# Finer-grained tail of the last FFN chunk: evacuation, final transposes, residual add and output store split across engines

A Trainium2 kernel in raw Bass, reviewed for correctness before it was run.

## The reference

~~~python
import numpy as np
import jax
import jax.numpy as jnp
def _softmax(x, axis=-1):
    return jax.nn.softmax(x, axis=axis)
def _gelu(x):
    return jax.nn.gelu(x, approximate=True)
def _silu(x):
    return jax.nn.silu(x)
def _sigmoid(x):
    return jax.nn.sigmoid(x)
def _layernorm(x, axis=-1, eps=1e-05):
    m = jnp.mean(x, axis=axis, keepdims=True)
    v = jnp.var(x, axis=axis, keepdims=True)
    return (x - m) / jnp.sqrt(v + eps)
def _scatter_add(tgt, idx, src, axis=0):
    return tgt.at[idx].add(src)
def _segment_sum(src, seg, n):
    return jax.ops.segment_sum(src, seg, n)
kernel_name = 'mk_flamingo_gated_d1_seqx_r4_4a05f3'
def setup_inputs(seed: int=0):
    np.random.seed(seed)
    _w = jnp.asarray
    def _rec_inputs():
        import jax
        import jax.numpy as jnp
        _rk = jax.random.key(seed)
        x = -0.0002928 + 1 * jax.random.normal(jax.random.fold_in(_rk, 1), (16, 100, 256), jnp.float32)
        _lenS = 100 - jax.random.randint(jax.random.fold_in(_rk, 7), (16,), 0, max(1, 100 // 4) + 1, jnp.int32)
        _lenS2 = 361 - jax.random.randint(jax.random.fold_in(_rk, 8), (16,), 0, max(1, 361 // 4) + 1, jnp.int32)
        _ctx_1024P = jax.random.normal(jax.random.fold_in(_rk, 11), (16, 16, 256), jnp.float32)
        _ctx_1024c = jax.random.dirichlet(jax.random.fold_in(_rk, 511), 0.3 * jnp.ones((16,), jnp.float32), (16, 361))
        _ctx_1024t = jnp.einsum('bsk,bkd->bsd', _ctx_1024c, _ctx_1024P)
        _ctx_1024t = _ctx_1024t * jax.lax.rsqrt(jnp.mean(jnp.square(_ctx_1024t)) + 1e-12) * 0.953939
        ctx_1024 = -1.39393e-06 + 0.999914 * (_ctx_1024t + 0.3 * jax.random.normal(jax.random.fold_in(_rk, 611), (16, 361, 256), jnp.float32))
        _g = jax.random.normal(jax.random.fold_in(_rk, 9001), (2, 1), jnp.float32)
        _g = jnp.sign(_g) * jnp.maximum(jnp.abs(_g), 1.0) + (_g == 0) * 1.0
        g_xattn = _g[0]
        g_ffn = _g[1]
        return (x, ctx_1024, g_xattn, g_ffn)
    x, ctx_1024, g_xattn, g_ffn = _rec_inputs()
    def _L0_xattn_setup():
        import jax, jax.numpy as jnp
        import numpy as np
        D_MODEL = 256
        N_HEADS = 16
        D_HEAD = D_MODEL // N_HEADS
        key = jax.random.key(seed)
        ks = jax.random.split(key, 11)
        B, T = (2, 512)
        s = 1.0 / np.sqrt(D_MODEL)
        return {'query': jax.random.normal(ks[0], (B, T, D_MODEL), dtype=jnp.float32), 'key': jax.random.normal(ks[1], (B, T, D_MODEL), dtype=jnp.float32), 'value': jax.random.normal(ks[2], (B, T, D_MODEL), dtype=jnp.float32), 'Wq': jax.random.normal(ks[3], (D_MODEL, D_MODEL), dtype=jnp.float32) * s, 'bq': jnp.zeros((D_MODEL,), dtype=jnp.float32), 'Wk': jax.random.normal(ks[4], (D_MODEL, D_MODEL), dtype=jnp.float32) * s, 'bk': jnp.zeros((D_MODEL,), dtype=jnp.float32), 'Wv': jax.random.normal(ks[5], (D_MODEL, D_MODEL), dtype=jnp.float32) * s, 'bv': jnp.zeros((D_MODEL,), dtype=jnp.float32), 'Wh': jax.random.normal(ks[6], (D_MODEL, D_MODEL), dtype=jnp.float32) * s, 'bh': jnp.zeros((D_MODEL,), dtype=jnp.float32)}
    _L0_xattn_all = _L0_xattn_setup()
    _L0_xattn_in = {k: v for k, v in _L0_xattn_all.items() if k in ('Wq', 'bq', 'Wk', 'bk', 'Wv', 'bv', 'Wh', 'bh')}
    del _L0_xattn_all
    def _L0_ffn_setup():
        import jax, jax.numpy as jnp
        import numpy as np
        B, S, D, F, E, R, K = (1, 128, 256, 1024, 8, 16, 2)
        SCALING = 32.0 / 16.0
        EPS = 1e-06
        def _forward(x, norm_w, w1, w3, w2, gate_w, a1, b1, a3, b3, a2, b2):
            Bq, Sq, Dq = x.shape
            nx = x * jax.lax.rsqrt(jnp.mean(x * x, axis=-1, keepdims=True) + EPS) * norm_w
            t = nx.reshape(-1, Dq)
            probs = jax.nn.softmax(t @ gate_w.T, axis=-1)
            topw, topi = jax.lax.top_k(probs, K)
            topw = topw / jnp.sum(topw, axis=-1, keepdims=True)
            weights = jnp.sum(jax.nn.one_hot(topi, E, dtype=t.dtype) * topw[..., None], axis=1)
            base1 = t @ w1.T
            base3 = t @ w3.T
            h1 = base1[None] + SCALING * jnp.einsum('etr,efr->etf', jnp.einsum('td,erd->etr', t, a1), b1)
            h3 = base3[None] + SCALING * jnp.einsum('etr,efr->etf', jnp.einsum('td,erd->etr', t, a3), b3)
            act = jax.nn.silu(h1) * h3
            out_e = jnp.einsum('etf,df->etd', act, w2) + SCALING * jnp.einsum('etr,edr->etd', jnp.einsum('etf,erf->etr', act, a2), b2)
            out = jnp.einsum('te,etd->td', weights, out_e)
            return out.reshape(Bq, Sq, Dq)
        key = jax.random.key(seed)
        ks = jax.random.split(key, 12)
        w = lambda k, shape: jax.random.normal(k, shape, dtype=jnp.float32) * 0.02
        return {'x': jax.random.normal(ks[0], (B, S, D), dtype=jnp.float32), 'norm_w': jnp.ones((D,), jnp.float32), 'w1': w(ks[1], (F, D)), 'w3': w(ks[2], (F, D)), 'w2': w(ks[3], (D, F)), 'gate_w': w(ks[4], (E, D)), 'a1': w(ks[5], (E, R, D)), 'b1': w(ks[6], (E, F, R)), 'a3': w(ks[7], (E, R, D)), 'b3': w(ks[8], (E, F, R)), 'a2': w(ks[9], (E, R, F)), 'b2': w(ks[10], (E, D, R))}
    _L0_ffn_all = _L0_ffn_setup()
    _L0_ffn_in = {k: v for k, v in _L0_ffn_all.items() if k in ('norm_w', 'w1', 'w3', 'w2', 'gate_w', 'a1', 'b1', 'a3', 'b3', 'a2', 'b2')}
    del _L0_ffn_all
    return {'x': x, 'ctx_1024': ctx_1024, 'g_xattn': g_xattn, 'g_ffn': g_ffn, 'L0_xattn_Wq': _L0_xattn_in['Wq'], 'L0_xattn_bq': _L0_xattn_in['bq'], 'L0_xattn_Wk': _L0_xattn_in['Wk'], 'L0_xattn_bk': _L0_xattn_in['bk'], 'L0_xattn_Wv': _L0_xattn_in['Wv'], 'L0_xattn_bv': _L0_xattn_in['bv'], 'L0_xattn_Wh': _L0_xattn_in['Wh'], 'L0_xattn_bh': _L0_xattn_in['bh'], 'L0_ffn_norm_w': _L0_ffn_in['norm_w'], 'L0_ffn_w1': _L0_ffn_in['w1'], 'L0_ffn_w3': _L0_ffn_in['w3'], 'L0_ffn_w2': _L0_ffn_in['w2'], 'L0_ffn_gate_w': _L0_ffn_in['gate_w'], 'L0_ffn_a1': _L0_ffn_in['a1'], 'L0_ffn_b1': _L0_ffn_in['b1'], 'L0_ffn_a3': _L0_ffn_in['a3'], 'L0_ffn_b3': _L0_ffn_in['b3'], 'L0_ffn_a2': _L0_ffn_in['a2'], 'L0_ffn_b2': _L0_ffn_in['b2']}
def reference(x, ctx_1024, g_xattn, g_ffn, L0_xattn_Wq, L0_xattn_bq, L0_xattn_Wk, L0_xattn_bk, L0_xattn_Wv, L0_xattn_bv, L0_xattn_Wh, L0_xattn_bh, L0_ffn_norm_w, L0_ffn_w1, L0_ffn_w3, L0_ffn_w2, L0_ffn_gate_w, L0_ffn_a1, L0_ffn_b1, L0_ffn_a3, L0_ffn_b3, L0_ffn_a2, L0_ffn_b2):
    import jax
    import jax.numpy as jnp
    def _L0_xattn_ref(query, key, value, Wq, bq, Wk, bk, Wv, bv, Wh, bh):
        import jax, jax.numpy as jnp
        import numpy as np
        D_MODEL = 256
        N_HEADS = 16
        D_HEAD = D_MODEL // N_HEADS
        B, T_src, _ = query.shape
        T_dst = key.shape[1]
        Q = query @ Wq.T + bq
        K = key @ Wk.T + bk
        V = value @ Wv.T + bv
        Q = Q.reshape(B, T_src, N_HEADS, D_HEAD).transpose(0, 2, 1, 3)
        K = K.reshape(B, T_dst, N_HEADS, D_HEAD).transpose(0, 2, 1, 3)
        V = V.reshape(B, T_dst, N_HEADS, D_HEAD).transpose(0, 2, 1, 3)
        dot = jnp.einsum('bhsd,bhtd->bhst', Q, K) / np.sqrt(D_HEAD)
        scores = jax.nn.softmax(dot, axis=-1)
        out = jnp.einsum('bhst,bhtd->bhsd', scores, V)
        out = out.reshape(B, T_src, D_MODEL)
        return out @ Wh.T + bh
    def _L0_ffn_ref(x, norm_w, w1, w3, w2, gate_w, a1, b1, a3, b3, a2, b2):
        import jax, jax.numpy as jnp
        import numpy as np
        B, S, D, F, E, R, K = (1, 128, 256, 1024, 8, 16, 2)
        SCALING = 32.0 / 16.0
        EPS = 1e-06
        def _forward(x, norm_w, w1, w3, w2, gate_w, a1, b1, a3, b3, a2, b2):
            Bq, Sq, Dq = x.shape
            nx = x * jax.lax.rsqrt(jnp.mean(x * x, axis=-1, keepdims=True) + EPS) * norm_w
            t = nx.reshape(-1, Dq)
            probs = jax.nn.softmax(t @ gate_w.T, axis=-1)
            topw, topi = jax.lax.top_k(probs, K)
            topw = topw / jnp.sum(topw, axis=-1, keepdims=True)
            weights = jnp.sum(jax.nn.one_hot(topi, E, dtype=t.dtype) * topw[..., None], axis=1)
            base1 = t @ w1.T
            base3 = t @ w3.T
            h1 = base1[None] + SCALING * jnp.einsum('etr,efr->etf', jnp.einsum('td,erd->etr', t, a1), b1)
            h3 = base3[None] + SCALING * jnp.einsum('etr,efr->etf', jnp.einsum('td,erd->etr', t, a3), b3)
            act = jax.nn.silu(h1) * h3
            out_e = jnp.einsum('etf,df->etd', act, w2) + SCALING * jnp.einsum('etr,edr->etd', jnp.einsum('etf,erf->etr', act, a2), b2)
            out = jnp.einsum('te,etd->td', weights, out_e)
            return out.reshape(Bq, Sq, Dq)
        return _forward(x, norm_w, w1, w3, w2, gate_w, a1, b1, a3, b3, a2, b2)
    x = x + jnp.tanh(g_xattn[0]) * _L0_xattn_ref(_layernorm(x, axis=-1), ctx_1024, ctx_1024, L0_xattn_Wq, L0_xattn_bq, L0_xattn_Wk, L0_xattn_bk, L0_xattn_Wv, L0_xattn_bv, L0_xattn_Wh, L0_xattn_bh)
    x = x + jnp.tanh(g_ffn[0]) * _L0_ffn_ref(_layernorm(x, axis=-1), L0_ffn_norm_w, L0_ffn_w1, L0_ffn_w3, L0_ffn_w2, L0_ffn_gate_w, L0_ffn_a1, L0_ffn_b1, L0_ffn_a3, L0_ffn_b3, L0_ffn_a2, L0_ffn_b2)
    return x
_drawn_inputs = setup_inputs
def setup_inputs(seed=0):
    import zlib
    import numpy as np
    out = dict(_drawn_inputs(seed))
    spreads = {'L0_xattn_bq': (0.0, 0.494),
     'L0_xattn_bk': (0.0, 0.8),
     'L0_xattn_bv': (0.0, 0.1),
     'L0_xattn_bh': (0.0, 0.1),
     'L0_ffn_norm_w': (1.0, 0.6)}
    factors = {'L0_ffn_gate_w': 8.0,
     'L0_ffn_a1': 8.0,
     'L0_ffn_b1': 8.0,
     'L0_ffn_a3': 8.0,
     'L0_ffn_b3': 8.0,
     'L0_ffn_a2': 8.0,
     'L0_ffn_b2': 8.0}
    for name, (base, spread) in spreads.items():
        noise = np.random.default_rng([zlib.crc32(name.encode()), seed]).standard_normal(out[name].shape)
        drawn = base * np.exp(spread * noise) if base else spread * noise
        out[name] = jnp.asarray(drawn.astype(out[name].dtype))
    for name, factor in factors.items():
        out[name] = (out[name] * factor).astype(out[name].dtype)
    return out
~~~

## The kernel before

This version passed the check below.

Parts that the change does not touch are left out, as marked.

~~~python
from contextlib import ExitStack
import concourse.bass as bass
from concourse import mybir
ALU = mybir.AluOpType
ACT = mybir.ActivationFunctionType
F32 = mybir.dt.float32
F32R = mybir.dt.float32r
U32 = mybir.dt.uint32
I32 = mybir.dt.int32
AX = mybir.AxisListType
B, S, D = 16, 100, 256
T, TP = 361, 362
H, DH = 16, 16
KT = D // 128
NQ = 4
T0 = [0, 121, 241]
TW = [121, 120, 120]
NT = len(T0)
UN = NQ * NT
VW = DH + 1
CS = 4 * S
NC = B // 4
E_, R, F = 8, 16, 1024
FT = F // 128
ER = E_ * R
LN_EPS, RMS_EPS = 1e-5, 1e-6
def spread(ap, axis, n):
    return ap.broadcast_to([n if i == axis else w for i, w in enumerate(ap.shape)])
def program(nc, x, ctxT, g_x, g_f, wqT, bq, wkT, bk, wvT, bv, whT, bh,
            norm_w, w1T, w3T, w2T, agT, b1T, b3T, a2T, b2T, out):
    es = ExitStack()
    with es:
        sb = lambda n, s, d=F32: es.enter_context(nc.sbuf_tensor(n, s, d))
        sem = lambda n: es.enter_context(nc.semaphore(n))
        o_dram = nc.dram_tensor("o_dram", [B, H * S, DH], F32, kind="Internal").ap()
        v_dram = nc.dram_tensor("v_dram", [H * S, DH], F32, kind="Internal").ap()
        q_dram = nc.dram_tensor("q_dram", [2, 128, NC, 4 * KT * S], F32, kind="Internal").ap()
# ... lines 38 to 66 left out
        with ExitStack() as early:
            sb0 = lambda n, s, d=F32: early.enter_context(nc.sbuf_tensor(n, s, d))
# ... lines 69 to 74 left out
        with ExitStack() as whole:
            w1, w3, b1s, b3s, a2 = [whole.enter_context(nc.sbuf_tensor(n, sh, F32)) for n, sh in shapes[0:5]]
            whole.enter_context(nc.sbuf_tensor("ag_gap", shapes[5][1], F32))
            ag, w2 = [whole.enter_context(nc.sbuf_tensor(n, sh, F32)) for n, sh in shapes[5:7]]
# ... lines 79 to 83 left out
        sba = lambda n, s, d=F32: mid.enter_context(nc.sbuf_tensor(n, s, d))
# ... lines 85 to 88 left out
        KS, QS = [None] * 3, [None] * 3
# ... lines 90 to 131 left out
        with ExitStack() as half:
            zt = half.enter_context(nc.sbuf_tensor("zt", [ER, 2, CS], F32))
# ... lines 134 to 139 left out
        ps = [es.enter_context(nc.psum_tensor(f"bank{i}", [128, 512], F32)) for i in range(8)]
# ... lines 141 to 149 left out
        LAST = NC * FT - 1
        TERMS = ((0, 0), (1, 0), (0, 1))
# ... lines 152 to 166 left out
        QD = 6 * 16
# ... lines 168 to 186 left out
        STEPS = range(-2, B + 2)
# ... lines 188 to 194 left out
        def _(sp):
            def x_load(c):
                sp.dma_start(xs[:, 4 * c:4 * c + 4, :], x[4 * c:4 * c + 4].rearrange("b s d -> s b d")).then_inc(x_in[c], 16)
            sp.dma_start(xs[:, 0:2, :], x[0:2].rearrange("b s d -> s b d")).then_inc(x_in[0], 16)
            sp.dma_start(wq[:], wqT).then_inc(m["wq_in"], 16)
            sp.dma_start(bqs[:], bq).then_inc(m["wq_in"], 16)
# ... lines 201 to 236 left out
                    for g in range(2):
                        k_stack(1, g)
                    for g in range(2, 4):
                        k_stack(1, g)
                    sp.dma_start(v_dram.rearrange("(h s) d -> h s d", h=H), spread(bv.rearrange("(h o d) -> h o d", h=H, o=1), 1, S)).then_inc(m["w_in"], 16)
                    sp.dma_start(wh[:], whT).then_inc(m["w_in"], 16)
                if has_k(i) and i >= 0:
                    wait(sp, "pe_st", i * UN)
                    sp.wait_ge(m["pe_s"], i * H + H)
                    sp.wait_ge(m["act_kh"], KT * (i + 3))
                    k_stack(i + 2, 0)
                if has_k(i) and i >= 0:
                    for g in range(1, 4):
                        k_stack(i + 2, g)
                if has_o(i):
                    wait(sp, "dve_on", i)
                    sp.dma_start(o_dram[i - 1].rearrange("(h s) d -> s h d", h=H), on[:]).then_inc(m["xo"], 16)
                if i == 0:
                    sp.wait_ge(m["w_in"], 2 * 16)
                    sp.dma_start(xr[:], v_dram.rearrange("(r c) d -> r (c d)", c=H)).then_inc(m["xi"], 16)
                if has_o(i):
                    wait(sp, "xo", 16 * i)
                    wait(sp, "pe_onT", i)
                    sp.dma_start(xr[:], o_dram[i - 1].rearrange("(r c) d -> r (c d)", c=H)).then_inc(m["xi"], 16)
            second_halves = ((w1[:, :, hi_half], w1T[:, :, hi_half]), (w3[:, :, hi_half], w3T[:, :, hi_half]), (b1s[:, hi_half], b1T[:, hi_half]),
                             (b3s[:, hi_half], b3T[:, hi_half]), (a2[:, hi_f], a2T[:, hi_f]), (w2[:, hi_f], w2T[:, hi_f]))
            for i in STEPS:
                body(i)
                if i == B - 1:
                    for dst, src in second_halves:
                        sp.dma_start(dst, src).then_inc(m["fw2_in"], 16)
            for b in range(0, B, 2):
                sp.wait_ge(m["f_out"], b // 2 + 1)
                sp.dma_start(out[b:b + 2].rearrange("b s d -> s b d"), xs[:, b:b + 2, :]).then_inc(m["done"], 16)
            sp.wait_ge(m["done"], 16 * (B // 2))
        @block.gpsimd
        def _(pool):
            nc.gpsimd.memset(ident[:], 0.0).then_inc(m["ident_ok"], 1)
            pool.wait_ge(m["ident_ok"], 1)
            nc.gpsimd.affine_select(out=ident[:], in_=ident[:], compare_op=ALU.not_equal, fill=1.0, base=0,
                                    pattern=[[-1, 128]], channel_multiplier=1).then_inc(m["ident_ok"], 1)
            nc.gpsimd.iota(erow_i[:], pattern=[[0, 1]], base=0, channel_multiplier=1).then_inc(m["iota_ok"], 1)
            for n in range(3):
                nc.gpsimd.memset(QS[n][:].bitcast(F32), 0.0).then_inc(m["zero"], 1)
            def low_w(w):
                pool.wait_ge(m["wkv_h"], w + 1)
                nc.gpsimd.tensor_tensor(wkv[:, w, 1], wst[:, w], wkv[:, w, 0].bitcast(F32), ALU.subtract).then_inc(m["wkv_l"], 1)
            def ctx_low(b):
                if b == 1:
                    pool.wait_ge(m["ctx_ha"], 1)
                else:
                    pool.wait_ge(m["ctx_h"], b if b else 1)
                nc.gpsimd.tensor_tensor(cth[:, b % 2, 1], craw[:, b % 2], cth[:, b % 2, 0].bitcast(F32), ALU.subtract).then_inc(m["ctx_l"], 1)
            def q_load(b, row, hl):
                src = q_dram[hl].rearrange("(g o p) c s -> o p g c s", g=4, o=2)[:, :, :, b // 4, b % 4 * KT * S:(b % 4 + 1) * KT * S]
                for odd in range(2):
                    pool.dma_start(QS[b % 3][row + DH * odd:row + DH * odd + DH, :, odd, :, :].rearrange("p g j s -> p g (j s)").bitcast(F32),
                                   src[odd]).then_inc(qst[b % 3], 16)
            def ctx_load(b):
                wait(pool, "ctx_l", b - 1)
                pool.dma_start(craw[:, b % 2, :, 0:T], ctxT[b]).then_inc(ctx_sw[b % 2], 16)
            def k_stack_low(b, g0=0, g1=4):
                pool.wait_ge(m["dve_kl"], KT * b + KT)
                for g in range(g0, g1):
                    pool.dma_start(KS[b % 3][64:96, g, :, :].rearrange("p j t -> p (j t)").bitcast(F32),
                                   kn[32 * g:32 * g + 32, b % 2, 1, :, :].rearrange("p j t -> p (j t)").bitcast(F32)).then_inc(klst[b % 3][g], 16)
            late = ((w1[:, :, lo_half], w1T[:, :, lo_half]), (w3[:, :, lo_half], w3T[:, :, lo_half]), (w2[:, lo_f], w2T[:, lo_f]),
                    (b1s[:, lo_half], b1T[:, lo_half]), (b3s[:, lo_half], b3T[:, lo_half]), (a2[:, lo_f], a2T[:, lo_f]), (ag[:], agT), (b2s[:], b2T))
# ... lines 305 to 323 left out
            def body(i):
# ... lines 325 to 334 left out
                if 2 <= i <= B - 3:
                    pool.wait_ge(m["xn_ok"], B - 2)
                    pool.wait_ge(m["tbh_ok"], 1)
                    for b in range(i - 2, B if i == B - 3 else i - 1):
                        nc.gpsimd.tensor_tensor(xs[:, b, :], xs[:, b, :], tbh[:], ALU.add).then_inc(m["xb_ok"], 1)
                if i >= 0 and has_k(i):
                    wait(pool, "pe_st", i * UN)
# ... lines 342 to 359 left out
            def second_u(n, low):
# ... lines 361 to 365 left out
                nc.gpsimd.tensor_tensor((uth, utl)[low][n % 2][:, 2:4], (uTh, uTl)[low][:].bitcast(F32),
                                        spread(md[:].rearrange("p (o s) -> p o s", o=1), 1, 2), ALU.mult).then_inc(m["p_u1"], 1)
            def slot_low(g, slot):
                pool.wait_ge(m["a_awh"], 2 * g + slot + 1)
# ... lines 370 to 397 left out
        def _(act):
            act.dma_start(xs[:, 2:4, :], x[2:4].rearrange("b s d -> s b d")).then_inc(x_half, 16)
            act.dma_start(wst[:, 0], wkT).then_inc(m["wk_in"], 16)
            act.dma_start(craw[:, 0, :, 0:T], ctxT[0]).then_inc(ctx_in[0], 16)
# ... lines 402 to 404 left out
            def high_w(w):
                wait(act, ("wk_in", "wv_in")[w], (32, 16)[w])
                nc.scalar.activation(wkv[:, w, 0], wst[:, w], ACT.Copy).then_inc(m["wkv_h"], 1)
            def ctx_high():
                act.wait_ge(ctx_in[1], 16)
                act.wait_ge(m["craw_ok"], 1)
                nc.scalar.activation(cth[:, 1, 0], craw[:, 1], ACT.Copy).then_inc(m["ctx_ha"], 1)
            def ctx_high_of(b):
                act.wait_ge(ctx_sw[b % 2], 16 * (b // 2))
                act.wait_ge(m["pe_v"], NT * (b - 1))
                nc.scalar.activation(cth[:, b % 2, 0], craw[:, b % 2], ACT.Copy).then_inc(m["ctx_h"], 1)
            def turned(n):
                act.wait_ge(m["xnT_t"], n + 1)
                nc.scalar.activation(xnT[:, :, 2 * n * S:2 * (n + 1) * S].rearrange("p k (b s) -> p b k s", b=2),
                                     (pT[2], pO)[n % 2][:, 0:2 * KT * S].rearrange("p (b k s) -> p b k s", b=2, k=KT),
                                     ACT.Copy).then_inc(m["xnT_ok"], 1)
            def q_high(c, j):
                act.wait_ge(m["q_mm"], c * KT + j + 1)
# ... lines 423 to 437 left out
            def v_out(b, t):
                bank = (pS[0], pS[1], pT[2])[t] if b == 0 else pP[1] if b == 1 and t == 1 else pP[0]
                act.wait_ge(m["pe_v"], NT * b + t + 1)
                nc.scalar.activation(va[0:TW[t], b % 3, t, :, 0:DH],
                                     bank[0:TW[t], 0:D].rearrange("p (h d) -> p h d", h=H),
                                     ACT.Copy).then_inc(m["act_v"], 1)
            def row_out(b, half):
                row_copy(b, half)
                row_send(b, half)
            def row_copy(b, half):
                act.wait_ge(m["pe_cT"], 2 * b + half + 1)
                wait(act, ("cr_a", "cr_b")[half], 16 * b)
                nc.scalar.activation(crow[:, half, :], row_bank(b, half)[0:H // 2, 0:S], ACT.Copy).then_inc(m["act_c"], 1)
            def row_send(b, half):
                act.wait_ge(m["act_c"], 2 * b + half + 1)
# ... lines 453 to 513 left out
            def w_high(p):
# ... lines 515 to 519 left out
                if p == 7:
                    act.wait_ge(m["fw2_in"], 6 * 16)
                nc.scalar.activation(high, whole_w, ACT.Copy).then_inc(m["a_w"], 1)
            def normed_x(n, k):
                b = 4 * n + k
                act.wait_ge(m["nw"], 13 if n < 2 else 26)
                wait(act, "pe_t1", 2 * n)
                nc.scalar.activation(tx[:, k], xs[:, b, :], ACT.Identity, bias=nms[:, b:b + 1], scale=scl[:, b:b + 1]).then_inc(m["a_tx"], 1)
            def tokens_high(n, j):
                act.wait_ge(m["pe_t1"], 2 * n + j + 1)
                if n == 0:
                    act.wait_ge(m["pe_st"], (B - 2) * UN)
                bank = pX[n][j]
                nc.scalar.activation(tth[n % 2][:, j], bank[:, 0:CS], ACT.Copy, scale=nw[:, j:j + 1]).then_inc(m["a_tth"], 1)
            def halves_of_weight(n):
                act.wait_ge(m["d_dm"], n + 1)
                wait(act, "pe_w", n)
                nc.scalar.activation(th[:], dm[:], ACT.Tanh, scale=0.5).then_inc(m["a_th"], 1)
            def u_high(n, a):
                act.wait_ge(m["pe_u"], 2 * n + a + 1)
                nc.scalar.activation(uTh[:, a], bU[n][a][:, 0:CS], ACT.Copy).then_inc(m["a_uh"], 1)
            def silu(g, slot):
                n = 2 * g + slot
# ... lines 543 to 545 left out
            def slot_high(g, slot):
                act.wait_ge(m["d_aw"], 2 * g + slot + 1)
                wait(act, "pe_z", g - 1)
                nc.scalar.activation(awh[:, g % 2, slot], hb[:, slot], ACT.Copy).then_inc(m["a_awh"], 1)
            def sum_high(g):
                act.wait_ge(m["d_aws"], g + 1)
                wait(act, "pe_fy", g - 1)
                nc.scalar.activation(awsh[:, g % 2], aws[:], ACT.Copy).then_inc(m["a_sh"], 1)
            def out_half(c):
                act.wait_ge(m["pe_b2"], 2 * c + 1)
                nc.scalar.activation(fo[:, 0], pY[0][:, 0:CS], ACT.Copy).then_inc(m["a_fo"], 1)
            def body(i):
                b = i + 2
                row_copy(i, 1)
                row_send(i, 1)
                if has_o(i):
                    wait(act, "pe_pv", i * UN)
                    wait(act, "pe_oT", i - 1)
                    nc.scalar.activation(osb[:].rearrange("p q s -> p (q s)"), pO[:, 0:CS], ACT.Copy).then_inc(m["act_o"], 1)
                expo(i, 0)
                k_high(b, 0)
# ... lines 567 to 586 left out
                if i == 0:
                    q_store(2)
                    act.wait_ge(m["sm_in"], 4 * 16)
                    nc.scalar.activation(tgx[:], gx[:], ACT.Tanh).then_inc(m["tg_ok"], 1)
                    nc.scalar.activation(tgf[:], gf[:], ACT.Tanh).then_inc(m["tgf_ok"], 1)
                if i == 1:
                    q_store(3)
            def late_step():
# ... lines 595 to 601 left out
                act.wait_ge(m["pe_oT"], B - 3)
                nc.scalar.activation(osb[:].rearrange("p q s -> p (q s)"), pO[:, 0:CS], ACT.Copy).then_inc(m["act_o"], 1)
                expo(B - 2, 0)
                row_send(B - 2, 1)
# ... lines 606 to 623 left out
            def last_step():
                row_copy(B - 1, 1)
                act.wait_ge(m["pe_pv"], (B - 1) * UN)
                act.wait_ge(m["pe_oT"], B - 2)
                nc.scalar.activation(osb[:].rearrange("p q s -> p (q s)"), pO[:, 0:CS], ACT.Copy).then_inc(m["act_o"], 1)
                row_send(B - 1, 1)
                w_high(6)
# ... lines 631 to 649 left out
            last_step()
            act.wait_ge(m["pe_pv"], B * UN)
            act.wait_ge(m["pe_oT"], B - 1)
            nc.scalar.activation(osb[:].rearrange("p q s -> p (q s)"), pO[:, 0:CS], ACT.Copy).then_inc(m["act_o"], 1)
            for g in range(NC * FT):
                c, f = g // FT, g % FT
                more = c + 1 < NC
                silu(g, 0)
                if c == 0 and 1 <= f < 4:
                    w_high(5 + 2 * f)
                    w_high(6 + 2 * f)
                if more and f < 2:
                    normed_x(c + 1, 2 * f)
                    normed_x(c + 1, 2 * f + 1)
                if more and f == 4:
                    halves_of_weight(c + 1)
                if c and f == 1:
                    out_half(c - 1)
                if g:
                    slot_high(g, 0)
                silu(g, 1)
                if g == 0:
                    slot_high(g, 0)
                slot_high(g, 1)
                if g < LAST:
                    sum_high(g)
                if more and f == 2:
                    tokens_high(c + 1, 0)
                    tokens_high(c + 1, 1)
                if more and f == 4:
                    u_high(c + 1, 0)
                    u_high(c + 1, 1)
            out_half(NC - 1)
        @block.vector
        def _(dve):
            nc.vector.memset(nmax[:], 0.0).then_inc(m["nm_ok"], 1)
            nc.vector.memset(va[:, :, :, :, DH:VW], 1.0).then_inc(m["va_ok"], 1)
            nc.vector.memset(craw[:, :, :, T:TP], 0.0).then_inc(m["craw_ok"], 1)
            nc.vector.memset(KS[0][96:97].bitcast(F32), 1.0).then_inc(m["ones"], 1)
            def ctx_high(b):
                if b == 0:
                    dve.wait_ge(ctx_in[0], 16)
                else:
                    dve.wait_ge(ctx_sw[b % 2], 16 * (b // 2))
                    dve.wait_ge(m["pe_v"], NT * (b - 1))
                nc.vector.tensor_copy(cth[:, b % 2, 0], craw[:, b % 2]).then_inc(m["ctx_h"], 1)
            def stat(c):
                dve.wait_ge(x_in[c], 16)
                for b in range(4 * c, 4 * c + 4):
                    if b == 2:
                        dve.wait_ge(x_half, 16)
                    nc.vector.bn_stats(stats[:, b, :], xs[:, b, :]).then_inc(m["st0"], 1)
            def spread_of(n, b0, b1):
                dve.wait_ge(m["st0"], b1)
                for b in range(b0, b1):
                    nc.vector.bn_aggr(mv[:, b, :], stats[:, b, :]).then_inc(m["st1"], 1)
                dve.wait_ge(m["st1"], b1)
                nc.vector.tensor_scalar(rv[:, b0:b1], mv[:, b0:b1, 1], LN_EPS, None, ALU.add).then_inc(m["st2"], 1)
                dve.wait_ge(m["st2"], n + 1)
                nc.vector.reciprocal(rv[:, b0:b1], rv[:, b0:b1]).then_inc(m["st3"], 1)
            def shift_of(n, b0, b1):
                dve.wait_ge(m["rstd_ok"], n + 1)
                nc.vector.scalar_tensor_tensor(nmr[:, b0:b1], mv[:, b0:b1, 0], -1.0, rstd[:, b0:b1], ALU.mult, ALU.mult).then_inc(m["nmr_ok"], 1)
                dve.wait_ge(m["nmr_ok"], n + 1)
            def normed(b0, b1):
                for b in range(b0, b1):
                    nc.vector.tensor_scalar(xn[:, b % 8, :], xs[:, b, :], rstd[:, b:b + 1], nmr[:, b:b + 1],
                                            ALU.mult, ALU.add).then_inc(m["xn_ok"], 1)
            def q_low(c, j, r=slice(0, 4)):
                dve.wait_ge(m["q_h"], c * KT + j + 1)
                nc.vector.scalar_tensor_tensor(qn[:, c % 2, 1, r, j, :], pT[j][:, r.start * S:r.stop * S].rearrange("p (b s) -> p b s", b=r.stop - r.start),
                                               bqs[:, j:j + 1], qn[:, c % 2, 0, r, j, :].bitcast(F32),
                                               ALU.add, ALU.subtract).then_inc(m["q_l"], 1)
            def k_low(b, j):
                dve.wait_ge(m["act_kh"], KT * b + j + 1)
# ... lines 725 to 727 left out
                nc.vector.scalar_tensor_tensor(kn[:, b % 2, 1, j, :], pP[(1, 0)[j]][:, 0:TP], bks[:, j:j + 1],
                                               kn[:, b % 2, 0, j, :].bitcast(F32), ALU.add, ALU.subtract).then_inc(m["dve_kl"], 1)
            def variance(b):
                dve.wait_ge(m["dve_x1"], b + 1)
                nc.vector.bn_stats(stats[:, b, :], xs[:, b, :]).then_inc(m["g0"], 1)
                dve.wait_ge(m["g0"], b + 1)
                nc.vector.bn_aggr(mv[:, b, :], stats[:, b, :]).then_inc(m["g1"], 1)
# ... lines 735 to 755 left out
            def tokens_low(n, j):
                dve.wait_ge(m["a_tth"], 2 * n + j + 1)
                bank = pX[n][j]
                nc.vector.scalar_tensor_tensor(ttl[n % 2][:, j], bank[:, 0:CS], nw[:, j:j + 1], tth[n % 2][:, j].bitcast(F32),
                                               ALU.mult, ALU.subtract).then_inc(m["d_ttl"], 1)
            def logits(n):
                dve.wait_ge(m["pe_g"], n + 1)
                nc.vector.tensor_reduce(lg[:], bG[n][0:S, 0:8 * E_].rearrange("p (b h e) -> p b e h", b=4, h=2), AX.X, ALU.add).then_inc(m["d_lg"], 1)
            def best_two(n):
                dve.wait_ge(m["d_lg"], n + 1)
# ... lines 766 to 779 left out
            def weights_of_two(n):
                dve.wait_ge(m["pe_w"], n + 1)
                for slot, half in ((0, 0.5), (1, -0.5)):
                    nc.vector.tensor_scalar(wbT[n % 2][:, slot], bW[n][:, 0:CS], half, 0.5, ALU.mult, ALU.add).then_inc(m["d_wb"], 1)
            def u_low(n, a):
                dve.wait_ge(m["a_uh"], 2 * n + a + 1)
                nc.vector.tensor_tensor(uTl[:, a], bU[n][a][:, 0:CS], uTh[:, a].bitcast(F32), ALU.subtract).then_inc(m["d_ul"], 1)
            def masks(n):
                dve.wait_ge(m["pe_ix"], n + 1)
                for slot in range(2):
                    nc.vector.tensor_scalar(mk[n % 2][:, slot], bI[n][slot][:, 0:CS], erow[:, 0:1], 2.0,
                                            ALU.is_equal, ALU.mult).then_inc(m["d_mk"], 1)
            def first_u(n, low):
                dve.wait_ge(m["d_mk"], 2 * n + 2)
                dve.wait_ge(m["d_ul"], 2 * n + 2)
                nc.vector.tensor_tensor((uth, utl)[low][n % 2][:, 0:2], (uTh, uTl)[low][:].bitcast(F32),
                                        spread(mk[n % 2][:, 0:1], 1, 2), ALU.mult).then_inc(m["d_u0"], 1)
            def second(n):
                dve.wait_ge(m["d_mk"], 2 * n + 2)
                nc.vector.tensor_tensor(md[:], mk[n % 2][:, 1], mk[n % 2][:, 0], ALU.subtract).then_inc(m["p_md"], 1)
            def second_u(n, low):
                dve.wait_ge(m["p_md"], n + 1)
                dve.wait_ge(m["d_ul"], 2 * n + 2)
                nc.vector.tensor_tensor((uth, utl)[low][n % 2][:, 2:4], (uTh, uTl)[low][:].bitcast(F32),
                                        spread(md[:].rearrange("p (o s) -> p o s", o=1), 1, 2), ALU.mult).then_inc(m["p_u1"], 1)
            def gated(g, slot):
                n = 2 * g + slot
# ... lines 807 to 809 left out
                wait(dve, "p_awl", n - 1)
                nc.vector.tensor_tensor(hb[:, slot], sil[:, slot], pU[1][:, 0:CS], ALU.mult).then_inc(m["d_hb"], 1)
            def weighted(g, slot):
                n = 2 * g + slot
                dve.wait_ge(m["d_hb"], n + 1)
                if g % FT == 0 and slot == 0:
                    dve.wait_ge(m["d_wb"], 2 * (g // FT) + 2)
                nc.vector.tensor_tensor(hb[:, slot], hb[:, slot], wbT[g // FT % 2][:, slot], ALU.mult).then_inc(m["d_aw"], 1)
            def summed(g):
                dve.wait_ge(m["d_aw"], 2 * g + 2)
                wait(dve, "a_sh", g)
                wait(dve, "p_sl", g)
                nc.vector.tensor_tensor(aws[:], hb[:, 0], hb[:, 1], ALU.add).then_inc(m["d_aws"], 1)
            def slot_low_last():
                dve.wait_ge(m["a_awh"], 2 * LAST + 2)
                dve.wait_ge(m["pe_z"], LAST - 1)
                nc.vector.tensor_tensor(awl[:, LAST % 2, 1], hb[:, 1], awh[:, LAST % 2, 1].bitcast(F32), ALU.subtract).then_inc(m["d_al"], 1)
            def low_rank_last(slot):
                dve.wait_ge(m["pe_z"], LAST + slot + 1)
                dve.wait_ge(m["pe_out"], 2 * (NC - 1))
                nc.vector.tensor_tensor(zt[:, slot], pZ[slot][:, 0:CS], mk[(NC - 1) % 2][:, slot], ALU.mult).then_inc(m["d_zt"], 1)
            def low_rank(c):
                dve.wait_ge(m["pe_z"], FT * (c + 1))
                wait(dve, "pe_out", 2 * c)
                for slot in range(2):
                    nc.vector.tensor_tensor(zt[:, slot], pZ[slot][:, 0:CS], mk[c % 2][:, slot], ALU.mult).then_inc(m["d_zt"], 1)
                dve.wait_ge(m["d_zt"], 2 * c + 2)
                wait(dve, "pe_b2", 2 * c)
                nc.vector.tensor_tensor(zm[:], zt[:, 0], zt[:, 1], ALU.add).then_inc(m["d_zm"], 1)
            def out_half(c):
                dve.wait_ge(m["pe_b2"], 2 * c + 2)
                nc.vector.tensor_copy(fo[:, 1], pY[1][:, 0:CS]).then_inc(m["d_fo"], 1)
            def added(c, pair):
                dve.wait_ge(m["pe_out"], 2 * c + pair + 1)
                xb = xs[:, 4 * c + 2 * pair:4 * c + 2 * pair + 2, :].rearrange("p b d -> p (b d)")
                nc.vector.scalar_tensor_tensor(xb, ps[6 + pair][0:S, 0:2 * D], tgf[0:S, :], xb, ALU.mult, ALU.add).then_inc(m["f_out"], 1)
            def shares(i):
                dve.wait_ge(m["pe_oT"], i)
                o3 = pP[1][0:S, :].rearrange("p (h c) -> p h c", c=32)
                nc.vector.reciprocal(rz[:].rearrange("p (h o) -> p h o", o=1), o3[:, :, DH:VW]).then_inc(m["dve_rz"], 1)
            def quotient(i):
# ... lines 851 to 853 left out
                nc.vector.tensor_tensor(on[:], o3[:, :, 0:DH], spread(rz[:].rearrange("p (h o) -> p h o", o=1), 2, DH),
                                        ALU.mult).then_inc(m["dve_on"], 1)
            def turned_o(i):
                dve.wait_ge(m["pe_onT"], i)
# ... lines 858 to 922 left out
            def body(i):
# ... lines 924 to 954 left out
                if i == 1:
                    dve.wait_ge(m["pe_y"], 1)
                    dve.wait_ge(m["tg_ok"], 1)
                    nc.vector.tensor_tensor(bhs[:], pP[1][0:S, 0:D], bhs[:], ALU.add).then_inc(m["bh_ok"], 1)
                    dve.wait_ge(m["bh_ok"], 1)
                    nc.vector.tensor_scalar(tbh[:], bhs[:], tgx[0:S, :], None, ALU.mult).then_inc(m["tbh_ok"], 1)
                elif has_y(i) and i < B - 3:
                    first_sum(i)
# ... lines 963 to 1044 left out
                if g < LAST:
                    summed(g)
                if c and f == 0:
                    low_rank(c - 1)
                if c and f == 1:
                    added(c - 1, 0)
                    added(c - 1, 1)
                if c == 0 and 1 <= f < 4:
                    w_low(5 + 2 * f)
                if g == 4:
                    variance(15)
                if more and f == 2:
                    tokens_low(c + 1, 0)
                    tokens_low(c + 1, 1)
                if more and f == 3:
                    logits(c + 1)
                    best_two(c + 1)
                if more and f == 4:
                    u_low(c + 1, 0)
                    u_low(c + 1, 1)
                if more and f == 5:
                    masks(c + 1)
                    first_u(c + 1, 0)
                if more and f == 6:
                    first_u(c + 1, 1)
                    weights_of_two(c + 1)
            low_rank_last(0)
            slot_low_last()
            low_rank_last(1)
            dve.wait_ge(m["d_zt"], 2 * NC)
            dve.wait_ge(m["pe_b2"], 2 * (NC - 1))
            nc.vector.tensor_tensor(zm[:], zt[:, 0], zt[:, 1], ALU.add).then_inc(m["d_zm"], 1)
            dve.wait_ge(m["pe_b2"], 2 * NC)
            for pair in range(2):
                cs = slice(pair * 2 * S, (pair + 1) * 2 * S)
                nc.vector.tensor_copy(fo[:, 1, cs], pY[1][:, cs]).then_inc(m["d_fo"], 1)
            added(NC - 1, 0)
            added(NC - 1, 1)
        @block.tensor
        def _(pe):
            mm = nc.tensor.matmul
            pe.wait_ge(m["ident_ok"], 2)
            def turn(n):
                if n == 1:
                    pe.wait_ge(m["xn1_ok"], 2)
                else:
                    pe.wait_ge(m["xn_ok"], 2 * n + 2 if n == 0 else 2 * n)
                if n == 2:
                    pe.wait_ge(m["act_v"], 3)
                wait(pe, "xnT_ok", n - 1)
                for k in range(2):
                    for j in range(KT):
                        last = nc.tensor.transpose((pT[2], pO)[n % 2][:, (k * KT + j) * S:(k * KT + j + 1) * S],
                                                   xn[:, (2 * n + k) % 8, j * 128:(j + 1) * 128], ident[0:S, 0:S])
                last.then_inc(m["xnT_t"], 1)
            def q_proj(c, j):
                if j == 0:
                    pe.wait_ge(m["wq_in"], 32)
                    pe.wait_ge(m["xnT_ok"], 2 * c + 2)
                if c:
                    pe.wait_ge(m["q_l"], c * KT + j + 1)
                for k in range(KT):
                    last = mm(pT[j][:, 0:CS], wq[:, k, j * 128:(j + 1) * 128], xnT[:, k, c * CS:(c + 1) * CS],
                              start=k == 0, stop=k == KT - 1)
                last.then_inc(m["q_mm"], 1)
            def k_proj(b, j):
                if j == 0:
                    pe.wait_ge(m["wkv_l"], 1)
                    pe.wait_ge(m["ctx_l"], b + 1)
                k_part(b, j, 0, 6)
            def k_part(b, j, p0, p1):
# ... lines 1116 to 1131 left out
            def s_head(b, h):
                n = b * H + h
                g, j = h // 4, h % 4 // 2
                if h == 0:
                    if b == 0:
                        pe.wait_ge(qs0, 64)
                    wait(pe, qst[b % 3], stacked(QD, b, b % 3) - (64 if b % 3 == 0 else 0))
                if h % 4 == 0:
                    wait(pe, kst[b % 3][g], stacked(32, b, b % 3))
# ... lines 1141 to 1155 left out
            def st_unit(b, u):
# ... lines 1157 to 1163 left out
                if b == 0 and u < KT:
                    pe.wait_ge(m["q_l"], KT * NC + KT - 1 + u)
                for j in range(KT):
                    last = mm(pT[u % 3][0:TW[t], j * 2 * S:(j + 1) * 2 * S],
# ... lines 1168 to 1211 left out
            def token_turn(n, j):
# ... lines 1213 to 1220 left out
                else:
                    pe.wait_ge(m["f_out"], 2 * (n - 1))
                pe.wait_ge(m["a_tx"], 4 * n + 4)
                for k in range(4):
# ... lines 1225 to 1322 left out
            def down(g, half):
                c, f = g // FT, g % FT
                ds = slice(half * 128, (half + 1) * 128)
                if f == 0 and c:
                    pe.wait_ge(m[("a_fo", "d_fo")[half]], c)
                if half == 0:
                    if g == 0:
                        pe.wait_ge(m["d_wb"], 2)
                        pe.wait_ge(m["p_w"], 7)
                    if g == FT // 2:
                        pe.wait_ge(m["d_w"], 6)
                    pe.wait_ge(m["a_sh"], g + 1)
                    pe.wait_ge(m["p_sl"], g + 1)
                for t, (hw, hc) in enumerate(TERMS):
                    last = mm(pY[half][:, 0:CS], (w2h, w2l)[hw][:, f, ds], (awsh, awsl)[hc][:, g % 2], start=f + t == 0, stop=False)
                if half:
                    last.then_inc(m["pe_fy"], 1)
            def low_last(slot):
                f = FT - 1
                pe.wait_ge(m["a_awh"], 2 * LAST + slot + 1)
                for w in (a2h, a2l):
                    mm(pZ[slot][:, 0:CS], w[:, f, :], awh[:, LAST % 2, slot], start=False, stop=False)
                if slot:
                    pe.wait_ge(m["d_al"], 1)
                else:
                    pe.wait_ge(m["p_awl"], 2 * LAST + 1)
                mm(pZ[slot][:, 0:CS], a2h[:, f, :], awl[:, LAST % 2, slot], start=False, stop=True).then_inc(m["pe_z"], 1)
            def down_last(slot):
                for half in range(2):
                    ds = slice(half * 128, (half + 1) * 128)
                    for t, (hw, hc) in enumerate(TERMS):
                        mm(pY[half][:, 0:CS], (w2h, w2l)[hw][:, FT - 1, ds], (awh, awl)[hc][:, LAST % 2, slot], start=False, stop=False)
            def out_turn_last():
                pe.wait_ge(m["d_wb"], 2 * NC)
                pe.wait_ge(m["a_fo"], NC)
                for k in range(4):
                    nc.tensor.transpose(ps[6 + k // 2][0:S, k % 2 * D:k % 2 * D + 128], fo[:, 0, k * S:(k + 1) * S], ident[:])
                for k in range(4):
                    if k % 2 == 0:
                        pe.wait_ge(m["d_fo"], NC + k // 2)
                    col = k % 2 * D + 128
                    last = nc.tensor.transpose(ps[6 + k // 2][0:S, col:col + 128], fo[:, 1, k * S:(k + 1) * S], ident[:])
                    if k % 2:
                        last.then_inc(m["pe_out"], 1)
            def down_low(c):
                pe.wait_ge(m["d_zm"], c + 1)
                for half in range(2):
                    mm(pY[half][:, 0:CS], b2s[:, half * 128:(half + 1) * 128], zm[:], start=False, stop=True).then_inc(m["pe_b2"], 1)
            def out_turn(c):
                pe.wait_ge(m["a_fo"], c + 1)
                pe.wait_ge(m["d_fo"], c + 1)
                pe.wait_ge(m["d_wb"], 2 * min(c + 2, NC))
                for k in range(4):
                    for half in range(2):
                        col = k % 2 * D + half * 128
                        last = nc.tensor.transpose(ps[6 + k // 2][0:S, col:col + 128], fo[:, half, k * S:(k + 1) * S], ident[:])
                    if k % 2:
                        last.then_inc(m["pe_out"], 1)
            def keep_warm(n):
                pe.wait_ge(m["q_l"], 3 * KT)
                for _ in range(n):
                    nc.tensor.transpose(pT[0][:, 0:128], ident[:], ident[:])
            for _ in range(34):
                nc.tensor.transpose(pP[0][:, 0:128], ident[:], ident[:])
            turn(0)
            turn(1)
            q_proj(0, 0)
            q_proj(0, 1)
            k_proj(0, 0)
            k_proj(0, 1)
            pe.wait_ge(m["wkv_l"], 2)
            v_proj(0, 0)
            v_proj(0, 1)
            v_proj(0, 2)
            turn(2)
            turn(3)
# ... lines 1399 to 1442 left out
            pe.wait_ge(ones_in, 32)
            pe.wait_ge(m["xnT_ok"], 2 * NC)
            def body(i):
                b = i + 2
# ... lines 1447 to 1625 left out
INPUTS = ("x ctxT g_x g_f wqT bq wkT bk wvT bv whT bh norm_w w1T w3T w2T agT b1T b3T a2T b2T").split()
def kernel(**inputs):
# ... lines 1628 to 1652 left out
    for n in INPUTS:
        arrays[n] = laid[n]
        args.append(nc.dram_tensor(n, laid[n].shape, mybir.dt.from_np(laid[n].dtype), kind="ExternalInput").ap())
    args.append(nc.dram_tensor("y", (B, S, D), F32, kind="ExternalOutput").ap())
# ... lines 1657 to 1660 left out
~~~

## The change

The change shortens the end of the kernel by splitting the last token chunk's work into smaller pieces. ScalarE takes over evacuating the second 200 columns of `pY[1]` while VectorE copies the first 200. The last two batches get their residual adds one at a time, each as soon as its own transposes are done. Batch 15 is stored from the ScalarE queue, so its store need not queue behind batch 14's on the sync queue.

~~~diff
--- before.py
+++ after.py
@@ -266,10 +266,11 @@
                     for dst, src in second_halves:
                         sp.dma_start(dst, src).then_inc(m["fw2_in"], 16)
             for b in range(0, B, 2):
                 sp.wait_ge(m["f_out"], b // 2 + 1)
-                sp.dma_start(out[b:b + 2].rearrange("b s d -> s b d"), xs[:, b:b + 2, :]).then_inc(m["done"], 16)
-            sp.wait_ge(m["done"], 16 * (B // 2))
+                n = 1 if b == B - 2 else 2
+                sp.dma_start(out[b:b + n].rearrange("b s d -> s b d"), xs[:, b:b + n, :]).then_inc(m["done"], 16)
+            sp.wait_ge(m["done"], 16 * (B // 2 + 1))
         @block.gpsimd
         def _(pool):
             nc.gpsimd.memset(ident[:], 0.0).then_inc(m["ident_ok"], 1)
             pool.wait_ge(m["ident_ok"], 1)
@@ -679,8 +680,12 @@
                 if more and f == 4:
                     u_high(c + 1, 0)
                     u_high(c + 1, 1)
             out_half(NC - 1)
+            act.wait_ge(m["pe_b2"], 2 * NC)
+            nc.scalar.activation(fo[:, 1, 2 * S:CS], pY[1][:, 2 * S:CS], ACT.Copy).then_inc(m["a_fo"], 1)
+            act.wait_ge(m["f_out"], 2 * NC + 1)
+            act.dma_start(out[B - 1:B].rearrange("b s d -> s b d"), xs[:, B - 1:B, :]).then_inc(m["done"], 16)
         @block.vector
         def _(dve):
             nc.vector.memset(nmax[:], 0.0).then_inc(m["nm_ok"], 1)
             nc.vector.memset(va[:, :, :, :, DH:VW], 1.0).then_inc(m["va_ok"], 1)
@@ -1074,13 +1079,14 @@
             dve.wait_ge(m["d_zt"], 2 * NC)
             dve.wait_ge(m["pe_b2"], 2 * (NC - 1))
             nc.vector.tensor_tensor(zm[:], zt[:, 0], zt[:, 1], ALU.add).then_inc(m["d_zm"], 1)
             dve.wait_ge(m["pe_b2"], 2 * NC)
-            for pair in range(2):
-                cs = slice(pair * 2 * S, (pair + 1) * 2 * S)
-                nc.vector.tensor_copy(fo[:, 1, cs], pY[1][:, cs]).then_inc(m["d_fo"], 1)
+            nc.vector.tensor_copy(fo[:, 1, 0:2 * S], pY[1][:, 0:2 * S]).then_inc(m["d_fo"], 1)
             added(NC - 1, 0)
-            added(NC - 1, 1)
+            for o in range(2):
+                dve.wait_ge(m["pe_out"], 2 * NC + o)
+                xb = xs[:, B - 2 + o, :]
+                nc.vector.scalar_tensor_tensor(xb, ps[7][0:S, o * D:(o + 1) * D], tgf[0:S, :], xb, ALU.mult, ALU.add).then_inc(m["f_out"], 1)
         @block.tensor
         def _(pe):
             mm = nc.tensor.matmul
             pe.wait_ge(m["ident_ok"], 2)
@@ -1357,13 +1363,15 @@
                 pe.wait_ge(m["a_fo"], NC)
                 for k in range(4):
                     nc.tensor.transpose(ps[6 + k // 2][0:S, k % 2 * D:k % 2 * D + 128], fo[:, 0, k * S:(k + 1) * S], ident[:])
                 for k in range(4):
-                    if k % 2 == 0:
-                        pe.wait_ge(m["d_fo"], NC + k // 2)
+                    if k == 0:
+                        pe.wait_ge(m["d_fo"], NC)
+                    if k == 2:
+                        pe.wait_ge(m["a_fo"], NC + 1)
                     col = k % 2 * D + 128
                     last = nc.tensor.transpose(ps[6 + k // 2][0:S, col:col + 128], fo[:, 1, k * S:(k + 1) * S], ident[:])
-                    if k % 2:
+                    if k:
                         last.then_inc(m["pe_out"], 1)
             def down_low(c):
                 pe.wait_ge(m["d_zm"], c + 1)
                 for half in range(2):
~~~

## The check

The check is the build for the chip, then a run in the instruction-level simulator with its race detector on. The run must end, and the outputs must be finite and agree with the reference within bounds. The ways it can end:

A. it passes
B. a data race: two accesses to the same memory (SBUF, PSUM or DRAM) that nothing orders, a PSUM bank conflict among them
C. a semaphore race: a wait that different increments can meet, or an increment or clear that is not ordered with a wait and can change what the wait sees
D. deadlock or hang: instructions wait on each other for ever, whether the build finds the cycle, the simulator stops, or the run times out
E. NaN or inf turns up in an output or on the way
F. wrong values: finite, but they differ from the reference by more than the check allows
G. a read of memory that was never written or still holds another tile's data, or an access out of bounds
H. the build refuses the kernel: no space, an operand or instruction that the hardware rules do not allow, or a check of the builder such as low-precision accumulation
I. the chip stops the program with an error

## The review, before the run

**Semaphore counts (NC=4, B=16, S=100).**
- `pe_out`: `out_turn` gives 2 for each of c=0..2, so 6. With `if k:`, `out_turn_last` adds 7, 8 and 9 at k=1, 2, 3. `added(3,0)` waits for 7 and the new loop for `2 * NC + o`, which is 8 and 9. These match.
- `f_out`: 6 from earlier chunks, then 7, 8, 9. SP at b=14 waits for 8 and sends only batch 14. ScalarE waits for 9 and sends batch 15. These match.
- `done`: eight SP stores and one ScalarE store give 9*16=144. SP waits for `16 * (B // 2 + 1)` = 144, the full total, so no partial mix of increments can satisfy it.
- `a_fo`: 4 after `out_half(3)`, then 5. PE waits for 4, then for `NC + 1`. `d_fo` ends at 4, and PE now asks only for `NC`. No wait lacks its increment.

**Deadlock.** `pe_b2`=8 precedes the ScalarE and VectorE copies. These feed the PE transposes, which feed the adds, which feed the stores. The chain has no cycle.

**fo.** VectorE writes `fo[:, 1, 0:2 * S]`, and k=0,1 read it behind `d_fo`. ScalarE writes `fo[:, 1, 2 * S:CS]`, and k=2,3 read it behind `a_fo` 5. The older PE reads from `out_turn(2)` and VectorE's older write precede `pe_b2` 8 through PE order and `d_fo`. Safe.

**xs and out.** SP reads `xs[:, 14:15]` after `f_out` 8 while VectorE may write batch 15, which is disjoint. ScalarE's store waits for `f_out` 9. The DRAM slices are disjoint. Safe.

**Shapes and numerics.** `xb` is [100,256], matching `ps[7][0:S, o * D:(o + 1) * D]`. The arithmetic is the same as before, and every column of `fo[:, 1]` is still written. Safe.

**PSUM bank ps[7].** This is the place that deserves the least trust. Each bank is [128, 512] fp32, which is one whole 2 KiB bank, so k=2 and k=3 share ps[7].

PE writes k=2's second half to columns 128:256 and raises `pe_out` to 8. It then goes straight on to k=3, writing columns 384:512 of the same bank on the same partitions 0:100. Nothing makes k=3 wait for VectorE.

VectorE's o=0 add waits only for 8 and reads `ps[7][0:S, 0:256]`. The columns are disjoint, but a TensorE write and a VectorE read of one bank and quadrant are left unordered. The Trainium skill's PSUM page says disjoint columns of one bank × quadrant still collide and that guarding must be by bank.

By rough timing, k=3 probably finishes while VectorE is still in `added(3,0)` on ps[6]. That is chance, and a detector that follows semaphore order gives no credit for it.

The old code raised `pe_out` only at k=1 and k=3, when a bank was complete. PE could then be filling ps[7] only while VectorE read ps[6].

**PSUM bank pY[1].** ScalarE and VectorE both wait for `pe_b2` 8, then read columns 200:400 and 0:200 of the same bank with no order between them. By rough estimate, ScalarE's second copy starts about when VectorE's copy ends, so the two may overlap. The same skill page counts read against read as a collision on the chip. A detector might ignore two reads, but it is less likely to ignore the write/read pair on ps[7].

The visible pre-change code keeps to whole-bank handoffs: `out_half` uses pY[0] on ScalarE and pY[1] on VectorE, and low parts wait for high parts before reading a shared bank. The new tail breaks that habit twice. The remaining way to pass is a detector that compares PSUM by bytes only.

Chances: A 0.26, B 0.66, C 0.02, D 0.01, E 0.005, F 0.015, G 0.01, H 0.01, I 0.01.
Forecast: B

## The result

The version failed with a data race.

~~~text
PsumBankConflict: PSUM bank conflict (core 0): Activation READ(bank1) and the earlier DVE READ(bank1) both use PSUM bank 1, partitions 0-31, and nothing orders them: the earlier instruction is DVE instruction #753 and engine Activation is only synchronized with DVE instructions through #752. Two engines may not access one 2048-byte PSUM bank within the same 32-partition quadrant at the same time, reads included and whether or not their bytes overlap (here partitions 0-127 on DVE and 0-127 on Activation): the bank is one single-ported RAM per partition and the hardware does not arbitrate. On trn2 the NEFF runs to completion and NRT reports TRAINIUM_NC_ERROR_TYPE_PSUM_COLLISION (NRT_EXEC_COMPLETED_WITH_ERR, code 1004), a colliding read can return corrupted data and a colliding Activation or DVE write is mostly dropped; measured for every pairing of a PE write, an Activation read or write and a DVE read or write in one block, clean across quadrants and across banks. Order the two with a semaphore wait, or put them on different banks. (neuron-cc's scheduler fences such pairs, in a pass concourse does not run; Tile serializes the accesses to each PSUM bank.)
Prior Instruction I-4505 : DVE TensorCopy wait:S[s_pe_b2]>=8 out=[dt.float32@fo_set+400:[[800, 128], [1, 200]]] in=[dt.float32@bank1_set:[[512, 128], [1, 200]]]  update:S[s_d_fo]++1
Current Instruction I-2654 : ACT Activation wait:S[s_pe_b2]>=8 out=[dt.float32@fo_set+600:[[800, 128], [1, 200]]] in=[dt.float32@bank1_set+200:[[512, 128], [1, 200]], 0, 1, 0] func=ActivationFunctionType.Copy  update:S[s_a_fo]++1
~~~

## The repair

A later version passed the same check. Against the failing version:

~~~diff
--- before.py
+++ after.py
@@ -675,20 +675,18 @@
                 if g < LAST:
                     sum_high(g)
                 if more and f == 2:
                     tokens_high(c + 1, 0)
                     tokens_high(c + 1, 1)
                 if more and f == 4:
                     u_high(c + 1, 0)
                     u_high(c + 1, 1)
             out_half(NC - 1)
-            act.wait_ge(m["pe_b2"], 2 * NC)
-            nc.scalar.activation(fo[:, 1, 2 * S:CS], pY[1][:, 2 * S:CS], ACT.Copy).then_inc(m["a_fo"], 1)
             act.wait_ge(m["f_out"], 2 * NC + 1)
             act.dma_start(out[B - 1:B].rearrange("b s d -> s b d"), xs[:, B - 1:B, :]).then_inc(m["done"], 16)
         @block.vector
         def _(dve):
             nc.vector.memset(nmax[:], 0.0).then_inc(m["nm_ok"], 1)
             nc.vector.memset(va[:, :, :, :, DH:VW], 1.0).then_inc(m["va_ok"], 1)
             nc.vector.memset(craw[:, :, :, T:TP], 0.0).then_inc(m["craw_ok"], 1)
             nc.vector.memset(KS[0][96:97].bitcast(F32), 1.0).then_inc(m["ones"], 1)
             def ctx_high(b):
@@ -1074,22 +1072,24 @@
                     first_u(c + 1, 1)
                     weights_of_two(c + 1)
             low_rank_last(0)
             slot_low_last()
             low_rank_last(1)
             dve.wait_ge(m["d_zt"], 2 * NC)
             dve.wait_ge(m["pe_b2"], 2 * (NC - 1))
             nc.vector.tensor_tensor(zm[:], zt[:, 0], zt[:, 1], ALU.add).then_inc(m["d_zm"], 1)
             dve.wait_ge(m["pe_b2"], 2 * NC)
-            nc.vector.tensor_copy(fo[:, 1, 0:2 * S], pY[1][:, 0:2 * S]).then_inc(m["d_fo"], 1)
+            for pair in range(2):
+                cs = slice(pair * 2 * S, (pair + 1) * 2 * S)
+                nc.vector.tensor_copy(fo[:, 1, cs], pY[1][:, cs]).then_inc(m["d_fo"], 1)
             added(NC - 1, 0)
+            dve.wait_ge(m["pe_out"], 2 * NC)
             for o in range(2):
-                dve.wait_ge(m["pe_out"], 2 * NC + o)
                 xb = xs[:, B - 2 + o, :]
                 nc.vector.scalar_tensor_tensor(xb, ps[7][0:S, o * D:(o + 1) * D], tgf[0:S, :], xb, ALU.mult, ALU.add).then_inc(m["f_out"], 1)
         @block.tensor
         def _(pe):
             mm = nc.tensor.matmul
             pe.wait_ge(m["ident_ok"], 2)
             def turn(n):
                 if n == 1:
                     pe.wait_ge(m["xn1_ok"], 2)
@@ -1358,25 +1358,23 @@
                     ds = slice(half * 128, (half + 1) * 128)
                     for t, (hw, hc) in enumerate(TERMS):
                         mm(pY[half][:, 0:CS], (w2h, w2l)[hw][:, FT - 1, ds], (awh, awl)[hc][:, LAST % 2, slot], start=False, stop=False)
             def out_turn_last():
                 pe.wait_ge(m["d_wb"], 2 * NC)
                 pe.wait_ge(m["a_fo"], NC)
                 for k in range(4):
                     nc.tensor.transpose(ps[6 + k // 2][0:S, k % 2 * D:k % 2 * D + 128], fo[:, 0, k * S:(k + 1) * S], ident[:])
                 for k in range(4):
-                    if k == 0:
-                        pe.wait_ge(m["d_fo"], NC)
-                    if k == 2:
-                        pe.wait_ge(m["a_fo"], NC + 1)
+                    if k % 2 == 0:
+                        pe.wait_ge(m["d_fo"], NC + k // 2)
                     col = k % 2 * D + 128
                     last = nc.tensor.transpose(ps[6 + k // 2][0:S, col:col + 128], fo[:, 1, k * S:(k + 1) * S], ident[:])
-                    if k:
+                    if k % 2:
                         last.then_inc(m["pe_out"], 1)
             def down_low(c):
                 pe.wait_ge(m["d_zm"], c + 1)
                 for half in range(2):
                     mm(pY[half][:, 0:CS], b2s[:, half * 128:(half + 1) * 128], zm[:], start=False, stop=True).then_inc(m["pe_b2"], 1)
             def out_turn(c):
                 pe.wait_ge(m["a_fo"], c + 1)
                 pe.wait_ge(m["d_fo"], c + 1)
                 pe.wait_ge(m["d_wb"], 2 * min(c + 2, NC))
~~~

## Which parts matter

Each of these was run through the same check:

- only the part of the repair at lines 684 to 685 (from `act.wait_ge(m["pe_b2"], 2 * NC)`) of the failing version: deadlocked ("DeadlockException: Deadlock detected! / simulate(): machine quiescent with 11 timeline(s) still parked — deadlock: /   core 0 I-2654: parked on SemWait { wait: SyncWait { sync_type: semaphore, id: 212, ant_name: Some("s_f_out"), wait_mode: sem_ge_imm, wait_value: Some(9), wait_reg: None }, receive_overhead_ns: 4 }")
- only the part of the repair at lines 1083 to 1086 (from `nc.vector.tensor_copy(fo[:, 1, 0:2 * S], pY[1][:, 0:2 * S]).then_inc(m`) of the failing version: failed with a data race, as before
- only the part of the repair at lines 1367 to 1373 (from `if k == 0:`) of the failing version: failed with a data race, as before
- the repair without its part at lines 684 to 685 (from `act.wait_ge(m["pe_b2"], 2 * NC)`) of the failing version: failed with a data race, as before
- the repair without its part at lines 1083 to 1086 (from `nc.vector.tensor_copy(fo[:, 1, 0:2 * S], pY[1][:, 0:2 * S]).then_inc(m`) of the failing version: deadlocked ("DeadlockException: Deadlock detected! / simulate(): machine quiescent with 11 timeline(s) still parked — deadlock: /   core 0 I-2654: parked on SemWait { wait: SyncWait { sync_type: semaphore, id: 212, ant_name: Some("s_f_out"), wait_mode: sem_ge_imm, wait_value: Some(9), wait_reg: None }, receive_overhead_ns: 4 }")
- the repair without its part at lines 1367 to 1373 (from `if k == 0:`) of the failing version: deadlocked ("DeadlockException: Deadlock detected! / simulate(): machine quiescent with 11 timeline(s) still parked — deadlock: /   core 0 I-2654: parked on SemWait { wait: SyncWait { sync_type: semaphore, id: 212, ant_name: Some("s_f_out"), wait_mode: sem_ge_imm, wait_value: Some(9), wait_reg: None }, receive_overhead_ns: 4 }")

## Why

**The fault.** Two engines read one PSUM bank, and no wait orders them. VectorE runs `nc.vector.tensor_copy(fo[:, 1, 0:2 * S], pY[1][:, 0:2 * S])`. ScalarE runs `nc.scalar.activation(fo[:, 1, 2 * S:CS], pY[1][:, 2 * S:CS], ACT.Copy)`. With S=100 and CS=400 they read columns 0:200 and 200:400 of `pY[1]`. The message shows both as reads of `bank1`, the second at offset 200.

Both waited on the same event, `2 * NC` = 8 on `pe_b2`. A shared release puts each reader after PE but says nothing about the two readers. ScalarE's latest link to VectorE here is that PE raises `pe_b2` after waiting for `d_zm`. That reaches VectorE's `zm` add, the engine instruction just before the copy in code order. It fits the message: ScalarE is "only synchronized with DVE instructions through #752", and the copy is #753.

Disjoint columns do not help. All 128 partitions of one 2048-byte bank are read, and the tool counts reads as well. The older tail had VectorE copy both halves of `pY[1]`, in sequence on one engine.

**What removes it.** The removal of ScalarE's wait and copy at lines 684 to 685 takes ScalarE off that bank. The runs decide this. The repair without that part still races, as do the other two parts applied alone. That part alone ends the race but deadlocks, so the other two parts are needed to rebalance the counts:
- With only the copy removed, `a_fo` stops at 4. In code order PE's `pe.wait_ge(m["a_fo"], NC + 1)` at k=2 comes before the transposes that raise `pe_out` to 8 and 9. PE waits there for 5, so `pe_out` stays at 7 and VectorE waits for 8. `f_out` then stays at 7, and ScalarE parks on 9, as printed.
- With PE left unrepaired, the same wait on `a_fo` blocks.
- With VectorE left unrepaired, `d_fo` ends at 4. PE's restored wait at k=2 asks for 5, and the same chain ends at ScalarE.

This is a cure: both halves of `pY[1]` are again read by one engine. The one-batch stores, the ScalarE store of batch 15, the `done` total of 144 and the two one-batch adds survive in the passing version, so they play no part in the failure.

**A second place.** By the failing version's code PE raises `pe_out` to 8 after k=2 and goes on to write k=3 into `ps[7]`. VectorE's o=0 add waits only for 8 and reads the same bank. The code shows nothing that orders these two. The repair closes this as well: `if k % 2:` gives 8 only after k=3, and VectorE waits for that before both adds.

No run tests this pair alone. Every partial run either raced as before or could not get past PE's wait at k=2. Whether it would have been reported is unsettled.

**Another repair, not run.** The split copy could stay if ScalarE waited for `d_fo` >= NC before its copy. This orders the reads but removes their overlap, and `ps[7]` would still need whole-bank signalling.

## On a chip

It can do harm on a chip: the Trainium skill's PSUM page measures a ScalarE read against a VectorE read in one bank and quadrant, disjoint columns included, as a `PSUM_COLLISION` with status 1004 and mostly wrong data for the colliding readers. The harm needs the two copies to overlap in time; one semaphore value releases both, but no run shown measures the overlap.

## The review in hindsight

The forecast of B was right, and the review named the failing pair: ScalarE and VectorE both wait for `pe_b2` 8 and read `pY[1]` "with no order between them".

It ranked that pair second. The step that went wrong is "A detector might ignore two reads, but it is less likely to ignore the write/read pair on ps[7]". The PSUM page it had just cited counts reads against reads, so that page gave no ground to discount this pair. The estimate of when the two copies overlap has no bearing on the detector's report, which goes by what orders the two engines.

The order of events could also be read from the code. VectorE's first `ps[7]` add needs `pe_out` 8, which follows `pe.wait_ge(m["a_fo"], NC + 1)`, which follows ScalarE's copy of `pY[1]`. The `pY[1]` pair therefore comes earlier in the chain. The `ps[7]` suspicion is sound from the code, but no run tested it by itself.

## What to carry to other kernels

When an evacuation is split between ScalarE and VectorE, check that the pieces lie in different PSUM banks or different 32-partition quadrants, or that a wait orders them; unordered accesses to disjoint columns of one bank and quadrant can collide even when both sides only read. Two engines that wait for the same semaphore value are each ordered by it after the producer, but that wait does not order them against each other. When work moves between engines, recount every semaphore it raised: undoing only the copy here left a wait for 5 on a semaphore that stopped at 4, and the kernel deadlocked.
